# A change to a kernel

A Trainium2 kernel in Tile for eight cores. Each change is traced through the code before it is run; then its result is given, and at the end why.

## The inputs

From the reference program:

~~~python
kernel_name = 'mk_adj_ffn_d1_adj_r2_8df035'
_drawn_inputs = setup_float32
def setup_float32(seed: int=0):
    np.random.seed(seed)
    _w = jnp.asarray
    def _rec_inputs():
        import jax
        import jax.numpy as jnp
        _gk = jax.random.key(0)
        x = 4.136e-05 + 0.9999 * jax.random.normal(jax.random.fold_in(_gk, 1), (4096, 256), jnp.float32)
        _a = jax.random.bernoulli(jax.random.fold_in(_gk, 2), 0.000488281, (4096, 4096))
        _a = jnp.logical_or(_a, jnp.swapaxes(_a, -1, -2))
        _a = jnp.logical_or(_a, jnp.eye(4096, dtype=bool))
        _af = _a.astype(jnp.float32)
        adj = _af
        return (x, adj)
    x, adj = _rec_inputs()
    def _L0_gnn_setup():
        import jax, jax.numpy as jnp
        import numpy as np
        N = 8192
        D_IN = 256
        D_OUT = 256
        AVG_DEG = 32.0
        key = jax.random.key(0)
        k1, k2, k3, k4 = jax.random.split(key, 4)
        p = AVG_DEG / N
        adjacency = (jax.random.uniform(k1, (N, N)) < p).astype(jnp.float32)
        adjacency = jnp.maximum(adjacency, adjacency.T)
        node_degree = jnp.sum(adjacency, axis=1, keepdims=True) + 1.0
        x = jax.random.normal(k2, (N, D_IN), dtype=jnp.float32)
        W = jax.random.normal(k3, (D_IN, D_OUT), dtype=jnp.float32) * (1.0 / np.sqrt(D_IN))
        b = jax.random.normal(k4, (D_OUT,), dtype=jnp.float32) * 0.01
        return {'x': x, 'adjacency': adjacency, 'node_degree': node_degree, 'W': W, 'b': b}
    _L0_gnn_all = _L0_gnn_setup()
    _L0_gnn_in = {k: v for k, v in _L0_gnn_all.items() if k in ('W', 'b')}
    del _L0_gnn_all
    def _L0_ffn_setup():
        import jax, jax.numpy as jnp
        import numpy as np
        IN_DIM = 256
        HID = 512
        E = 16
        TOPK = 2
        key = jax.random.key(0)
        ks = jax.random.split(key, 8)
        s = 0.02
        x = jax.random.normal(ks[0], (4, 1024, IN_DIM), dtype=jnp.float32)
        Wr = jax.random.normal(ks[1], (IN_DIM, E), dtype=jnp.float32) * s
        br = jnp.zeros((E,), dtype=jnp.float32)
        W1 = jax.random.normal(ks[2], (E, IN_DIM, HID), dtype=jnp.float32) * s
        b1 = jnp.zeros((E, HID), dtype=jnp.float32)
        W2 = jax.random.normal(ks[3], (E, HID, IN_DIM), dtype=jnp.float32) * s
        b2 = jnp.zeros((E, IN_DIM), dtype=jnp.float32)
        return {'x': x, 'Wr': Wr, 'br': br, 'W1': W1, 'b1': b1, 'W2': W2, 'b2': b2}
    _L0_ffn_all = _L0_ffn_setup()
    _L0_ffn_in = {k: v for k, v in _L0_ffn_all.items() if k in ('Wr', 'br', 'W1', 'b1', 'W2', 'b2')}
    del _L0_ffn_all
    return {'x': x, 'adj': adj, 'L0_gnn_W': _L0_gnn_in['W'], 'L0_gnn_b': _L0_gnn_in['b'], 'L0_ffn_Wr': _L0_ffn_in['Wr'], 'L0_ffn_br': _L0_ffn_in['br'], 'L0_ffn_W1': _L0_ffn_in['W1'], 'L0_ffn_b1': _L0_ffn_in['b1'], 'L0_ffn_W2': _L0_ffn_in['W2'], 'L0_ffn_b2': _L0_ffn_in['b2']}
def setup_float32(seed=0):
    import zlib
    import numpy as np
    out = dict(_drawn_inputs(seed))
    spreads = {'L0_ffn_br': (0.0, 0.287), 'L0_ffn_b1': (0.0, 0.8), 'L0_ffn_b2': (0.0, 0.272)}
    factors = {'L0_gnn_b': 8.0}
    for name, (base, spread) in spreads.items():
        noise = np.random.default_rng([zlib.crc32(name.encode()), seed]).standard_normal(out[name].shape)
        drawn = base * np.exp(spread * noise) if base else spread * noise
        out[name] = jnp.asarray(drawn.astype(out[name].dtype))
    for name, factor in factors.items():
        out[name] = (out[name] * factor).astype(out[name].dtype)
    return out
def setup_inputs():
    return {k: jnp.asarray(v).astype(jnp.bfloat16) for k, v in setup_float32(0).items()}
~~~

## The kernel

This version passes the check below. Lines that stand in the diff are not repeated here, as marked.

~~~python
import concourse.bass as bass
import concourse.tile as tile
from concourse import mybir
from concourse.masks import make_identity
from concourse.libnrt import PhysicalAddress, get_dma_mask_from_physical, logical_to_physical_core_id
ALU = mybir.AluOpType
ACTF = mybir.ActivationFunctionType
BF = mybir.dt.bfloat16
FP16 = mybir.dt.float16
F32 = mybir.dt.float32
I32 = mybir.dt.int32
U32 = mybir.dt.uint32
U16 = mybir.dt.uint16
AX = mybir.AxisListType
PSUM = bass.MemoryType.PSUM
RG = [list(range(8))]
def input_shard_spec():
    s = ("core_a", "core_b", "hbm")
    return {"adj": (s, None)}
def kernel(tc, ins, outs):
    nc = tc.nc
    x, adj = ins["x"], ins["adj"]
    W, b = ins["L0_gnn_W"], ins["L0_gnn_b"]
    Wr, br = ins["L0_ffn_Wr"], ins["L0_ffn_br"]
    W1, b1, W2, b2 = ins["L0_ffn_W1"], ins["L0_ffn_b1"], ins["L0_ffn_W2"], ins["L0_ffn_b2"]
    out = outs[0]
    V, S, G, T = nc.vector, nc.scalar, nc.gpsimd, nc.tensor
# ... lines 28 to 33 stand in the diff
        W1sb = [sb.tile([128, 2, 512], BF, name=f"W1_{e}") for e in range(16)]
        W2sb = [sb.tile([128, 4, 256], BF, name=f"W2_{e}") for e in range(16)]
        Wsb = sb.tile([128, 2, 256], BF, name="Wsb")
        Wrsb = sb.tile([128, 2, 16], BF, name="Wrsb")
        bbc = sb.tile([128, 256], BF, name="bbc")
        brbc = sb.tile([128, 16], BF, name="brbc")
        b1sb = sb.tile([16, 512], BF, name="b1sb")
        b2sb = sb.tile([16, 256], BF, name="b2sb")
        nc.scalar.dma_start(out=Wsb[:], in_=W[:, :].rearrange("(r p) d -> p r d", p=128))
        nc.scalar.dma_start(out=Wrsb[:], in_=Wr[:, :].rearrange("(r p) e -> p r e", p=128))
        nc.scalar.dma_start(out=bbc[:], in_=b[:].partition_broadcast(128))
        nc.scalar.dma_start(out=brbc[:], in_=br[:].partition_broadcast(128))
        nc.scalar.dma_start(out=b1sb[:], in_=b1[:, :])
        nc.scalar.dma_start(out=b2sb[:], in_=b2[:, :])
        ident = sb.tile([128, 128], BF, name="ident")
        make_identity(nc, ident[:])
        ones = sb.tile([128, 128], BF, name="ones")
        V.memset(ones[:], 1.0)
        zeros = sb.tile([128, 512], BF, name="zeros")
        V.memset(zeros[:], 0.0)
        epst = sb.tile([128, 1], F32, name="epst")
        V.memset(epst[:], 1e-5)
        sq0 = sb.tile([128, 1], F32, name="sq0")
        S.activation(sq0[:], epst[:], ACTF.Sqrt)
        tri = sb.tile([128, 128], BF, name="tri")
        G.affine_select(out=tri[:], in_=ones[:], compare_op=ALU.is_gt, fill=0.0, base=0,
                        pattern=[[1, 128]], channel_multiplier=-1)
        def iota(shape, dt, pattern, base=0, cm=0, nm=""):
            t = sb.tile(shape, dt, name=nm)
            G.iota(t[:], pattern=pattern, base=base, channel_multiplier=cm, allow_small_or_imprecise_dtypes=True)
# ... lines 64 to 92 stand in the diff
            sd = wk.tile([128, n], F32, name="sd" + nm)
            rs = wk.tile([128, n], F32, name="rs" + nm, bufs=4)
            nmr = wk.tile([128, n], F32, name="nmr" + nm, bufs=4)
            S.activation(sd[:], mv[:, :, 1], ACTF.Sqrt, bias=epst[:], scale=1.0)
            V.reciprocal(rs[:], sd[:])
            V.scalar_tensor_tensor(nmr[:], mv[:, :, 0], -1.0, rs[:], op0=ALU.mult, op1=ALU.mult)
            return rs, nmr
# ... lines 100 to 105 stand in the diff
                nc.sync.dma_start(out=xr[:, c * 4:(c + 1) * 4, :],
                                  in_=x[c * 512:(c + 1) * 512, :].rearrange("(t p) d -> p t d", p=128))
            def ldA(it, c):
                nc.sync.dma_start_transpose(out=AT[it][:, c * 16:(c + 1) * 16, :],
                                            in_=adj[it * 128:(it + 1) * 128, c * 2048:(c + 1) * 2048])
            for c in range(4):
                ldx(c)
            ldA(0, 0)
            ldA(1, 0)
            ldx(4)
            ldx(5)
            ldA(2, 0)
            ldx(6)
            ldx(7)
# ... lines 120 to 125 stand in the diff
            degp = pp.tile([128, 4], F32, name="x")
            T.matmul(degp[:], zeros[:, 0:128], zeros[:, 0:4], start=True, stop=False, skip_group_check=True)
            wu = pp.tile([128, 512], F32, name="tp")
            for c in range(4):
                for k in range(4 if c < 3 else 12):
                    T.matmul(wu[:], zeros[:, 0:128], xr[:, c * 4:c * 4 + 2, :].rearrange("p t d -> p (t d)"), start=True, stop=True)
            def ln1(src, dst, n, stats, engs):
                mv = wk.tile([128, n, 2], F32, name="mv", bufs=4)
                for k in range(n):
                    if stats[k] == "S":
                        jk = wk.tile([128, 256], BF, name="jk")
                        e2 = wk.tile([128, 2], F32, name="e2")
                        S.activation(jk[:], src[:, k, :], ACTF.Square, scale=0.0625, accum_out=e2[:, 0:1])
                        S.activation(jk[:], src[:, k, :], ACTF.Identity, scale=1.0 / 256, accum_out=mv[:, k, 0:1])
                        V.tensor_tensor(e2[:, 1:2], mv[:, k, 0:1], mv[:, k, 0:1], op=ALU.mult)
                        V.tensor_tensor(mv[:, k, 1:2], e2[:, 0:1], e2[:, 1:2], op=ALU.subtract)
                        continue
                    st = wk.tile([128, 6], F32, name="st", bufs=4)
                    V.bn_stats(st[:], src[:, k, :])
                    V.bn_aggr(mv[:, k, :], st[:])
                rs, nmr = ln_coef(mv, n, "a")
                for k in range(n):
                    if engs[k] == "S":
                        S.activation(dst[:, k, :], src[:, k, :], ACTF.Identity, bias=nmr[:, k:k + 1], scale=rs[:, k:k + 1])
                    elif engs[k] == "G":
                        G.tensor_scalar(dst[:, k, :], src[:, k, :], rs[:, k:k + 1], nmr[:, k:k + 1], op0=ALU.mult, op1=ALU.add)
                    else:
                        V.tensor_scalar(dst[:, k, :], src[:, k, :], rs[:, k:k + 1], nmr[:, k:k + 1], op0=ALU.mult, op1=ALU.add)
            ln1(xo, xno, 4, "VVVV", "VVSS")
            for c in range(8):
                ln1(xr[:, c * 4:(c + 1) * 4, :], xn[:, c * 4:(c + 1) * 4, :], 4, "SVVV", "SGGV")
            def pre(it):
                xoT = pp.tile([128, 2, 128], BF, name="sm", bufs=2)
                for d in range(2):
                    T.transpose(xoT[:, d, :], xno[:, it, d * 128:(d + 1) * 128], ident[:])
                xoTs = wk.tile([128, 2, 128], BF, name="xoTs")
                S.copy(xoTs[:], xoT[:])
                zw = pp.tile([128, 256], F32, name="zp", bufs=2)
                for d in range(2):
                    T.matmul(zw[:], xoTs[:, d, :], Wsb[:, d, :], start=d == 0, stop=d == 1)
                V.tensor_tensor(zb[:, it, :], zw[:], bbc[:], op=ALU.add)
            plt = [pp.tile([128, 2, 2, 128], F32, name="pl", bufs=2) for _ in range(2)]
            for i in range(2):
                T.matmul(plt[i][:].rearrange("p a b c -> p (a b c)"), zeros[:, 0:128], zeros[:], start=True, stop=False,
                         skip_group_check=True)
            def agg(it, c):
                pl = plt[it // 2][:, it % 2, :, :]
                nz = fr.tile([128, 16, 128], BF, name="nz", bufs=2)
                V.tensor_scalar(nz[:], AT[it][:, c * 16:(c + 1) * 16, :], 0.0, None, op0=ALU.not_equal)
                for k in range(16):
                    jt = c * 16 + k
                    for d in range(2):
                        T.matmul(pl[:, d, :], xn[:, jt, d * 128:(d + 1) * 128], AT[it][:, jt, :], start=False,
                                 stop=c == 1 and k == 15, skip_group_check=True)
                    T.matmul(degp[:, it:it + 1], nz[:, k, :], ones[:, 0:1], start=False, stop=c == 1 and k == 15,
                             skip_group_check=True)
                if c == 0:
                    for d in range(2):
                        T.matmul(pl[:, d, :], xno[:, it, d * 128:(d + 1) * 128], ident[:], start=False, stop=False,
                                 skip_group_check=True)
                return pl
            def after(inst, prev):
                tc.add_manual_dep(inst.ins, prev.ins.name,
                                  mybir.DependencyInfo(mybir.DependencyClass.NoSync, mybir.DependencyReason.DATA),
                                  reason="order")
            marks = {}
            def keep_warm(n, prev):
                for _ in range(n):
                    after(T.matmul(acc[0][:, 0, :], zeros[:, 0:128], zeros[:, 0:256], start=True, stop=True,
                                   skip_group_check=True), prev)
            def post(it, pl):
                plT = wk.tile([128, 2, 128], BF, name="plT")
                S.copy(plT[:], pl[:])
                zp = pp.tile([128, 256], F32, name="zp", bufs=2)
                for d in range(2):
                    zi = T.matmul(zp[:], plT[:, d, :], Wsb[:, d, :], start=d == 0, stop=d == 1)
                if it == 3:
                    keep_warm(12, zi)
                    keep_warm(8, marks["rk2"])
                dg = wk.tile([128, 1], F32, name="dg")
                V.tensor_scalar(dg[:], degp[:, it:it + 1], 1.0, None, op0=ALU.max)
                V.reciprocal(dinv[:, it:it + 1], dg[:])
                z = wk.tile([128, 256], F32, name="z")
                V.scalar_tensor_tensor(z[:], zp[:], dinv[:, it:it + 1], zb[:, it, :], op0=ALU.mult, op1=ALU.add)
                x1 = wk.tile([128, 256], F32, name="x1")
                marks[f"x{it}"] = V.scalar_tensor_tensor(x1[:], z[:], 0.0, xo[:, it, :], op0=ALU.max, op1=ALU.add)
                st = wk.tile([128, 6], F32, name="st", bufs=4)
                V.bn_stats(st[:], x1[:])
                mv = wk.tile([128, 1, 2], F32, name="mvb")
                V.bn_aggr(mv[:, 0, :], st[:])
                h2 = h2a[:, it, :]
                sd = wk.tile([128, 1], F32, name="sdb")
                S.activation(sd[:], mv[:, :, 1], ACTF.Sqrt, bias=epst[:], scale=1.0)
                if it == 3:
                    rs = wk.tile([128, 1], F32, name="rsb")
                    V.reciprocal(rs[:], sd[:])
                    marks["h3"] = V.tensor_scalar(h2, x1[:], mv[:, 0, 0:1], rs[:], op0=ALU.subtract, op1=ALU.mult)
                else:
                    rs = wk.tile([128, 1], F32, name="rsb")
                    nm = wk.tile([128, 1], F32, name="nmrb")
# ... lines 226 to 232 stand in the diff
                    T.transpose(tp[:, r, :], h2[:, r * 128:(r + 1) * 128], ident[:])
                h2T = wk.tile([128, 2, 128], BF, name="h2T")
                S.copy(h2T[:], tp[:])
                lp = pp.tile([128, 16], F32, name="sm", bufs=2)
                for r in range(2):
                    li = T.matmul(lp[:], h2T[:, r, :], Wrsb[:, r, :], start=r == 0, stop=r == 1)
                if it == 3:
                    keep_warm(9, li)
                V.tensor_tensor(lg[:, it, :], lp[:], brbc[:], op=ALU.add)
                V.max(mx[:, it, :], lg[:, it, :])
                mi = wk.tile([128, 8], U32, name="mi", bufs=4)
                V.max_index(mi[:], mx[:, it, :], lg[:, it, :])
                V.tensor_tensor(oh[:, it, :, :], ie16[:].unsqueeze(1).to_broadcast([128, 2, 16]),
                                mi[:, 0:2].unsqueeze(2).to_broadcast([128, 2, 16]), op=ALU.is_equal)
                rk = pp.tile([128, 16], F32, name="tp")
                for c in range(2):
                    T.matmul(rk[:], tri[:], oh[:, it, c, :], start=c == 0, stop=it == 0 and c == 1)
                for j in range(it):
                    for c in range(2):
                        marks[f"rk{it}"] = T.matmul(rk[:], ones[:], oh[:, j, c, :], start=False,
# ... lines 253 to 272 stand in the diff
            S.copy(b1T[:], bt[:])
            for it in range(4):
                pre(it)
            for it in range(4):
                agg(it, 0)
            acc = []
            for it in range(4):
                if it == 3:
                    pl3 = agg(it, 1)
                    acc.append(pp.tile([128, 2, 256], F32, name="pl", bufs=2))
                    post(it, pl3)
                else:
                    post(it, agg(it, 1))
# ... lines 286 to 334 stand in the diff
                             start=it == 0, stop=it == 3)
                if r == 1:
# ... lines 337 to 350 stand in the diff
                hp = pp.tile([128, 4, 2, 64], F32, name="zp", bufs=2)
                x_ = xg[i, "s"]
                for t in range(k):
                    for m in range(4):
                        for r in range(2):
                            T.matmul(hp[:, m, t, :], tiles[2 * i + t][0][:, r, m * 128:(m + 1) * 128],
# ... lines 357 to 369 stand in the diff
                k = ntl(i)
                yp = pp.tile([128, 2, 2, 64], F32, name="sm", bufs=2)
                for t in range(k):
                    for r in range(2):
# ... lines 374 to 380 stand in the diff
                ypt[i] = yT
            def tr(i):
# ... lines 383 to 396 stand in the diff
                    T.matmul(acc[it // 2][:, it % 2, :], Ct[i][:, it * 128:(it + 1) * 128], ot[i][:], start=False,
                             stop=i == NP - 1 and it % 2 == 1, skip_group_check=True)
            def ldst(ks):
                for k in ks:
                    ekr = nc.values_load(eki[0:1, k:k + 1], engines=SP, min_val=0, max_val=15)
                    nc.sync.dma_start(out=Wk[k][0][:], in_=W1[bass.ds(ekr, 1), :, :].rearrange("a (r p) h -> p (a r) h", p=128))
                    nc.sync.dma_start(out=Wk[k][1][:], in_=W2[bass.ds(ekr, 1), :, :].rearrange("a (r p) h -> p (a r) h", p=128))
            with tc.manual_schedule(engines={mybir.EngineType.PE, mybir.EngineType.Activation}):
# ... lines 405 to 416 stand in the diff
                V.tensor_tensor(sel[:], ex[:], Ma[:], op=ALU.mult)
                sm = sb.tile([128, 4], F32, name="sm_")
# ... lines 419 to 478 stand in the diff
                                     skip_group_check=True)
# ... lines 480 to 487 stand in the diff
                        w2m(i)
                    if i == 1:
                        ct = pp.tile([16, 4, 128], BF, name="tp")
                        for it in range(4):
                            T.transpose(ct[:, it, :], cb[:, it, :], ident[:])
                        S.copy(cbT[:], ct[:])
                    if i == 3:
                        E = sb.tile([16, 16], BF, name="E")
                        V.tensor_scalar(E[:], ek[0:16, :], ipart[0:16, :], None, op0=ALU.is_equal)
                        bk = pp.tile([128, 4, 16], F32, name="tp")
# ... lines 498 to 520 stand in the diff
            for h in range(2):
                nc.scalar.dma_start(out=out[h * 256:(h + 1) * 256, :].rearrange("(q p) d -> p q d", p=128), in_=res[h][:])
            with tc.collective(replica_groups=RG, shared_outs=[e_[:] for e_ in every], sems=2) as cc:
                for arm in tc.SwitchCoreId([mybir.EngineType.Pool], n=256):
                    rank = arm.logical % 8
                    first = arm.logical - rank
                    def phys(r):
                        return logical_to_physical_core_id(first + r, arm.node_id_4)
                    if not rank:
                        cc.wait_entry_barrier(synchronizes=[e_[:] for e_ in every])
                    for h in range(2):
                        if rank:
                            dst = PhysicalAddress.from_phys(phys(0), node_id=arm.node_id_4)
                            cc.remote_dma(every[h][:, rank - 1, :], res[h][:].rearrange("p q d -> p (q d)"),
                                          remote_sem=cc.sems[h], pid=dst.pnc, routing_id=dst.rid,
                                          dma_engine_mask=get_dma_mask_from_physical(int(arm) % 128, phys(0)))
                        else:
                            n = sum(bin(get_dma_mask_from_physical(phys(r), int(arm) % 128)).count("1") for r in range(1, 8))
                            cc.wait_inc(cc.sems[h], n, acquire=[every[h][:]])
            for h in range(2):
                with nc.allow_non_contiguous_dma(reason="rows of 512 bytes"):
                    for q in range(2):
                        (nc.sync if h else nc.scalar).dma_start(
                            out=out[512:4096, :].rearrange("(r h q p) d -> h q p r d", r=7, h=2, q=2, p=128)[h, q],
                            in_=every[h][:, :, q * 256:(q + 1) * 256])
~~~

## The check

Each version is built for the chip and then run in the instruction-level simulator with its race detector on. The run must end, and the outputs must be finite and agree with the reference within bounds. A version can fail by a data race, a semaphore race, a deadlock, NaN or inf, wrong values, a read of memory that it has not written, or a refusal by the build. The simulator fills memory that was never written with NaN and refuses most reads of bytes that still belong to an earlier tile. Tile gives a tile its slot at its first write; tiles of one tag take their slots in the order in which the code first writes them, while other ready work may be reordered; a deadlock over slots is found when the kernel is built.

## Change 1, to the kernel above

~~~diff
--- before.py
+++ after.py
@@ -28,6 +28,8 @@
     pid = nc.partition_id()
     SP = [mybir.EngineType.SP]
     NOV = 15
+    NP = 16
+    NB = 8
     with tc.sbuf_pool(name="sb", bufs=1) as sb, tc.tile_pool(name="wk", bufs=2) as wk:
         xo = sb.tile([128, 4, 256], BF, name="xo")
         nc.scalar.dma_start(out=xo[:], in_=x[bass.ds(pid * 512, 512), :].rearrange("(t p) d -> p t d", p=128))
@@ -64,29 +66,29 @@
             return t
         ie16 = iota([128, 16], U32, [[1, 16]], nm="ie16")
         it64 = iota([128, 64], FP16, [[1, 64]], base=1, nm="it64")
-        itov = iota([128, NOV * 64], FP16, [[1, NOV * 64]], base=1, nm="itov")
         it512 = iota([128, 512], FP16, [[1, 512]], nm="it512")
         ipart = iota([128, 1], F32, [[0, 1]], cm=1, nm="ipart")
+        z16 = sb.tile([128, 16], F32, name="z16")
+        V.memset(z16[:], 0.0)
         thr = iota([128, 7], F32, [[64, 7]], base=64, nm="thr")
         kk = iota([128, 16], F32, [[1, 16]], nm="kk")
-        vals = sb.tile([128, 4, 5], BF, name="vals")
-        G.iota(vals[:, :, 0:1], pattern=[[0, 4], [0, 1]], base=0, channel_multiplier=1, allow_small_or_imprecise_dtypes=True)
-        G.iota(vals[:, :, 1:2], pattern=[[128, 4], [0, 1]], base=0, channel_multiplier=0, allow_small_or_imprecise_dtypes=True)
-        ess = sb.tile([128, 8], F32, name="ess")
-        G.iota(ess[0:64, :], pattern=[[2, 8]], base=0, channel_multiplier=0, allow_small_or_imprecise_dtypes=True)
-        G.iota(ess[64:128, :], pattern=[[2, 8]], base=1, channel_multiplier=0, allow_small_or_imprecise_dtypes=True)
+        i128 = iota([128, 128], FP16, [[1, 128]], nm="i128")
+        tokc = iota([128, 4], F32, [[128, 4]], cm=1, nm="tokc")
+        e64 = iota([128, 16], F32, [[64, 16]], base=-1, nm="e64")
+        k2 = iota([128, 16], F32, [[-64, 16]], base=960, nm="k2")
         h2d = nc.dram_tensor("h2d", [512, 256], BF)
-        xno = sb.tile([128, 4, 256], BF, name="xno")
+        every = [sb.tile([128, 7, 512], BF, name=f"every{h}") for h in range(2)]
+        od = nc.dram_tensor("od", [NB * 128 + 1, 256], BF)
+        nc.scalar.dma_start(out=od[NB * 128:NB * 128 + 1, :], in_=zeros[0:1, 0:256])
         h2a = sb.tile([128, 4, 256], BF, name="h2a")
         xb = sb.tile([128, 4, 256], F32, name="xb")
-        zb = sb.tile([128, 4, 256], F32, name="zb")
         dinv = sb.tile([128, 4], F32, name="dinv")
         Ma = sb.tile([128, 4, 16], BF, name="Ma")
         oh = sb.tile([128, 4, 2, 16], BF, name="oh")
         lg = sb.tile([128, 4, 16], F32, name="lg")
         mx = sb.tile([128, 4, 8], F32, name="mx")
         R1 = sb.tile([128, 4, 16], FP16, name="R1")
-        Pst = sb.tile([128, 4, 1024], BF, name="Pst")
+        Pst = sb.tile([128, 4, 512], BF, name="Pst")
         b1T = sb.tile([128, 4, 16], F32, name="b1T")
         cbT = sb.tile([16, 4, 128], BF, name="cbT")
         def ln_coef(mv, n, nm):
@@ -100,6 +102,8 @@
         with tc.tile_pool(name="pp", bufs=1, space=PSUM) as pp:
           with tc.tile_pool(name="fr", bufs=1) as fr:
             xr = fr.tile([128, 32, 256], BF, name="xr")
+            zb = fr.tile([128, 4, 256], F32, name="zb")
+            xno = fr.tile([128, 4, 256], BF, name="xno")
             xn = fr.tile([128, 32, 256], BF, name="xn")
             AT = [fr.tile([128, 32, 128], BF, name=f"AT{i}") for i in range(4)]
             def ldx(c):
@@ -120,6 +124,8 @@
             ldA(3, 0)
             for it in range(4):
                 ldA(it, 1)
+            for h in range(2):
+                G.memset(every[h][:], 0.0)
             for e in range(16):
                 nc.sync.dma_start(out=W1sb[e][:], in_=W1[e, :, :].rearrange("(r p) h -> p r h", p=128))
                 nc.sync.dma_start(out=W2sb[e][:], in_=W2[e, :, :].rearrange("(r p) h -> p r h", p=128))
@@ -226,7 +232,7 @@
                     V.reciprocal(rs[:], sd[:])
                     V.scalar_tensor_tensor(nm[:], mv[:, :, 0], -1.0, rs[:], op0=ALU.mult, op1=ALU.mult)
                     S.activation(h2, x1[:], ACTF.Identity, bias=nm[:], scale=rs[:])
-                nc.sync.dma_start(out=h2d[it * 128:(it + 1) * 128, :], in_=h2)
+                G.dma_start(out=h2d[it * 128:(it + 1) * 128, :], in_=h2)
                 G.tensor_tensor(xb[:, it, :], x1[:], h2, op=ALU.add)
                 tp = pp.tile([128, 2, 128], BF, name="sm", bufs=2)
                 for r in range(2):
@@ -253,20 +259,18 @@
                                                     stop=j == it - 1 and c == 1)
                 V.tensor_tensor(Ma[:, it, :], oh[:, it, 0, :], oh[:, it, 1, :], op=ALU.add)
                 V.scalar_tensor_tensor(R1[:, it, :], rk[:], 1.0, Ma[:, it, :], op0=ALU.add, op1=ALU.mult)
-                G.tensor_copy(vals[:, it, 2:3], mi[:, 0:1])
             def mkP(it):
                 if it < 2:
-                    df = fr.tile([128, 1024], BF, name="df", bufs=1)
-                    G.tensor_tensor(df[:].rearrange("p (e s) -> p e s", e=16),
-                                    it64[:].unsqueeze(1).to_broadcast([128, 16, 64]),
-                                    R1[:, it, :].unsqueeze(2).to_broadcast([128, 16, 64]), op=ALU.subtract)
+                    df = fr.tile([128, 512], BF, name="df", bufs=1)
+                    G.tensor_tensor(df[:].rearrange("p (e s) -> p e s", e=8),
+                                    it64[:].unsqueeze(1).to_broadcast([128, 8, 64]),
+                                    R1[:, it, 0:8].unsqueeze(2).to_broadcast([128, 8, 64]), op=ALU.subtract)
                     after(V.tensor_scalar(Pst[:, it, :], df[:], 0.0, None, op0=ALU.is_equal), marks["x3" if it == 0 else "h3"])
                     return
-                ne = 4
-                for e in range(0, 16, ne):
-                    V.tensor_tensor(Pst[:, it, e * 64:(e + ne) * 64].rearrange("p (e s) -> p e s", e=ne),
-                                    it64[:].unsqueeze(1).to_broadcast([128, ne, 64]),
-                                    R1[:, it, e:e + ne].unsqueeze(2).to_broadcast([128, ne, 64]), op=ALU.is_equal)
+                for e in range(0, 8, 4):
+                    V.tensor_tensor(Pst[:, it, e * 64:(e + 4) * 64].rearrange("p (e s) -> p e s", e=4),
+                                    it64[:].unsqueeze(1).to_broadcast([128, 4, 64]),
+                                    R1[:, it, e:e + 4].unsqueeze(2).to_broadcast([128, 4, 64]), op=ALU.is_equal)
             bt = pp.tile([128, 4, 16], BF, name="tp")
             for m in range(4):
                 T.transpose(bt[:, m, :], b1sb[:, m * 128:(m + 1) * 128], ident[0:16, 0:16])
@@ -286,49 +290,21 @@
             for it in range(4):
                 mkP(it)
           with tc.tile_pool(name="stg", bufs=1, reuse_waits="tile") as sg:
-            Pov = sg.tile([128, 4, NOV * 64], BF, name="Pov")
-            Wk = [(sg.tile([128, 2, 512], BF, name=f"w1k{k}"), sg.tile([128, 4, 256], BF, name=f"w2k{k}")) for k in range(11)] \
-                + [(W1sb[k], W2sb[k]) for k in range(NOV - 11)]
+            Wk = [(sg.tile([128, 2, 512], BF, name=f"w1k{k}"), sg.tile([128, 4, 256], BF, name=f"w2k{k}")) for k in range(13)] \
+                + [(W1sb[k], W2sb[k]) for k in range(NOV - 13)]
             tiles = [(W1sb[e], W2sb[e]) for e in range(16)] + Wk
-            every = [sg.tile([128, 7, 512], BF, name=f"every{h}") for h in range(2)]
-            for h in range(2):
-                G.memset(every[h][:], 0.0)
             acc.append(pp.tile([128, 2, 256], F32, name="pl", bufs=2))
             for i in range(2):
                 T.matmul(acc[i][:].rearrange("p a b -> p (a b)"), zeros[:, 0:128], zeros[:], start=True, stop=False,
                          skip_group_check=True)
             b1k = sb.tile([128, 4, 16], F32, name="b1k")
-            def meta(P, ng, ntile, es, nm):
-                tw = pp.tile([128, 8, 5], F32, name="tp")
-                for g in range(ng):
-                    n = min(128, ntile * 64 - g * 128)
-                    for it in range(4):
-                        T.matmul(tw[0:n, g, :], P[:, it, g * 128:g * 128 + n], vals[:, it, :], start=it == 0, stop=it == 3)
-                tws = sb.tile([128, 8, 5], F32, name="tws" + nm)
-                if ntile % 2:
-                    V.tensor_copy(tws[:, 0:ng - 1, :], tw[:, 0:ng - 1, :])
-                    V.tensor_copy(tws[0:64, ng - 1, :], tw[0:64, ng - 1, :])
-                    V.memset(tws[64:128, ng - 1, :], 0.0)
-                else:
-                    V.tensor_copy(tws[:], tw[:])
-                toki = sb.tile([128, 8], U32, name="toki" + nm)
-                V.tensor_tensor(toki[:], tws[:, :, 0], tws[:, :, 1], op=ALU.add)
-                tok = sb.tile([128, 8], F32, name="tok" + nm)
-                V.tensor_tensor(tok[:], tws[:, :, 0], tws[:, :, 1], op=ALU.add)
-                w = sb.tile([128, 8], F32, name="w" + nm)
-                V.tensor_tensor(w[:], tws[:, :, 2], es[:], op=ALU.is_equal)
-                V.tensor_tensor(w[:], w[:], tws[:, :, 3], op=ALU.mult)
-                V.tensor_tensor(w[:], w[:], tws[:, :, 4], op=ALU.add)
-                return tok, w, toki
             xg, xd, hst, ypt, ot, Ct = {}, {}, {}, {}, {}, {}
-            NP = 16
             ntl = lambda i: 1 if i == NP - 1 else 2
-            meta_r = {}
             def gather(G_, r):
                 if r == 0:
                     xg[G_] = pp.tile([128, 2, 256], F32, name="x")
                     for h in range(2):
-                        xg[2 * G_ + h, "s"] = wk.tile([128, 2, 128], BF, name="xg", bufs=4)
+                        xg[2 * G_ + h, "s"] = sg.tile([128, 2, 128], BF, name="xg", bufs=4)
                 xgp = xg[G_]
                 for it in range(4):
                     T.matmul(xgp[:, r, :], h2a[:, it, r * 128:(r + 1) * 128], Pst[:, it, G_ * 256:G_ * 256 + 256],
@@ -337,14 +313,14 @@
                     for h in range(2):
                         S.copy(xg[2 * G_ + h, "s"][:], xgp[:, :, h * 128:(h + 1) * 128])
             def fetch(i):
-                xd[i] = sg.tile([128, 256], BF, name="xd", bufs=6)
+                xd[i] = sg.tile([128, 256], BF, name="xd", bufs=12)
                 G.indirect_dma_start(xd[i][:], None, h2d[:, :],
-                                     bass.IndirectOffsetOnAxis(ap=meta_r[i // 8][2][:, i % 8:i % 8 + 1], axis=0))
+                                     bass.IndirectOffsetOnAxis(ap=toki[:, i:i + 1], axis=0))
             def trx(i):
                 xp = pp.tile([128, 2, 128], BF, name="x")
                 for r in range(2):
                     T.transpose(xp[:, r, :], xd[i][:, r * 128:(r + 1) * 128], ident[:])
-                xg[i, "s"] = wk.tile([128, 2, 128], BF, name="xg", bufs=4)
+                xg[i, "s"] = sg.tile([128, 2, 128], BF, name="xg", bufs=4)
                 V.tensor_copy(xg[i, "s"][:], xp[:])
             def w1(i):
                 k = ntl(i)
@@ -357,13 +333,13 @@
                                      x_[:, r, t * 64:t * 64 + 64], start=r == 0, stop=r == 1)
                 bT = b1T if i < 8 else b1k
                 g = i % 8
-                hb = wk.tile([128, 4, 2, 64], F32, name="hb")
+                hb = sg.tile([128, 4, 2, 64], F32, name="hb", bufs=2)
                 V.tensor_tensor(hb[:, :, 0:k, :], hp[:, :, 0:k, :],
                                 bT[:, :, g * 2:g * 2 + k].unsqueeze(3).to_broadcast([128, 4, k, 64]), op=ALU.add)
                 hst[i] = hb
             def gel(i):
                 k = ntl(i)
-                hs = wk.tile([128, 4, 2, 64], BF, name="hs")
+                hs = sg.tile([128, 4, 2, 64], BF, name="hs", bufs=2)
                 S.activation(hs[:, :, 0:k, :], hst[i][:, :, 0:k, :], ACTF.Gelu)
                 hst[i] = hs
             def w2m(i):
@@ -374,7 +350,7 @@
                         for m in range(4):
                             T.matmul(yp[:, r, t, :], tiles[2 * i + t][1][:, m, r * 128:(r + 1) * 128],
                                      hst[i][:, m, t, :], start=m == 0, stop=m == 3)
-                yT = wk.tile([128, 2, 128], BF, name="yT")
+                yT = sg.tile([128, 2, 128], BF, name="yT", bufs=2)
                 if k == 1:
                     V.memset(yT[:, :, 64:128], 0.0)
                 S.copy(yT[:, :, 0:k * 64].rearrange("p r (t s) -> p r t s", s=64), yp[:, :, 0:k, :])
@@ -383,14 +359,19 @@
                 tp = pp.tile([128, 2, 128], BF, name="tp")
                 for r in range(2):
                     T.transpose(tp[:, r, :], ypt[i][:, r, :], ident[:])
-                o = wk.tile([128, 256], BF, name="o", bufs=4)
+                if i < NB:
+                    if i % 2 == 0:
+                        ot[i] = ot[i + 1] = sg.tile([128, 2, 256], BF, name="o2", bufs=2)
+                    S.copy(ot[i][:, i % 2, :].rearrange("p (r d) -> p r d", r=2), tp[:])
+                    if i % 2 == 1:
+                        nc.scalar.dma_start(out=od[(i - 1) * 128:(i + 1) * 128, :].rearrange("(h p) d -> p h d", p=128), in_=ot[i][:])
+                    return
+                o = sg.tile([128, 256], BF, name="o", bufs=4)
                 S.copy(o[:].rearrange("p (r d) -> p r d", r=2), tp[:])
                 ot[i] = o
             def mkC(i):
-                tok, w, _ = meta_r[i // 8]
-                g = i % 8
-                C = wk.tile([128, 512], BF, name="C", bufs=3)
-                V.tensor_scalar(C[:], it512[:], tok[:, g:g + 1], w[:, g:g + 1], op0=ALU.is_equal, op1=ALU.mult)
+                C = sg.tile([128, 512], BF, name="C", bufs=3)
+                V.tensor_scalar(C[:], it512[:], tw[:, 0, i:i + 1], tw[:, 1, i:i + 1], op0=ALU.is_equal, op1=ALU.mult)
                 Ct[i] = C
             def comb(i):
                 for it in range(4):
@@ -405,12 +386,71 @@
                 cp = pp.tile([128, 16], F32, name="tp")
                 for j in range(4):
                     T.matmul(cp[:], ones[:], Ma[:, j, :], start=j == 0, stop=j == 3)
+                cmp = wk.tile([128, 16, 7], F32, name="cmp")
+                V.tensor_tensor(cmp[:], cp[:].unsqueeze(2).to_broadcast([128, 16, 7]),
+                                thr[:].unsqueeze(1).to_broadcast([128, 16, 7]), op=ALU.is_gt)
+                nov = sb.tile([128, 16], F32, name="nov")
+                V.reduce_sum(nov[:], cmp[:], axis=AX.X)
+                inc_ = sb.tile([128, 16], F32, name="inc_")
+                V.tensor_tensor_scan(inc_[:], nov[:], z16[:], 0.0, op0=ALU.add, op1=ALU.add)
+                obm = sb.tile([128, 16], F32, name="obm")
+                V.tensor_tensor(obm[:], inc_[:], nov[:], op=ALU.subtract)
+                V.scalar_tensor_tensor(obm[:], obm[:], 64.0, k2[:], op0=ALU.mult, op1=ALU.add)
+                t1 = sb.tile([128, 4, 16], F32, name="t1")
+                V.tensor_tensor(t1[:], R1[:], e64[:].unsqueeze(1).to_broadcast([128, 4, 16]), op=ALU.add)
+                av = sb.tile([128, 4, 16], F32, name="av")
+                V.scalar_tensor_tensor(av[:], R1[:], 64.0, obm[:].unsqueeze(1).to_broadcast([128, 4, 16]), op0=ALU.is_gt, op1=ALU.mult)
+                V.tensor_tensor(av[:], av[:], t1[:], op=ALU.add)
+                a1 = sb.tile([128, 4, 2, 16], F32, name="a1")
+                V.tensor_tensor(a1[:], av[:].unsqueeze(2).to_broadcast([128, 4, 2, 16]), oh[:], op=ALU.mult)
+                sl = sb.tile([128, 8], F32, name="sl")
+                V.reduce_sum(sl[:], a1[:].rearrange("p a b e -> p (a b) e"), axis=AX.X)
+                si = sb.tile([128, 8], U32, name="si")
+                V.tensor_copy(si[:], sl[:])
+                sa = sb.tile([128, 8], U32, name="sa")
+                V.tensor_scalar(sa[:], si[:], 7, None, op0=ALU.logical_shift_right)
+                sbi = sb.tile([128, 8], U32, name="sbi")
+                V.tensor_scalar(sbi[:], si[:], 127, None, op0=ALU.bitwise_and)
+                sbf = sb.tile([128, 8], F32, name="sbf")
+                V.tensor_copy(sbf[:], sbi[:])
+                Bh = sg.tile([128, 8, 128], FP16, name="Bh")
+                Ah = sb.tile([128, 8, 16], FP16, name="Ah")
+                AV = sb.tile([128, 2, 8, 16], FP16, name="AV")
+                V.tensor_tensor(Ah[:], ie16[:].unsqueeze(1).to_broadcast([128, 8, 16]),
+                                sa[:].unsqueeze(2).to_broadcast([128, 8, 16]), op=ALU.is_equal)
+                V.tensor_tensor(AV[:, 0, :, :].rearrange("p (t c) e -> p t (c e)", c=2),
+                                Ah[:].rearrange("p (t c) e -> p t (c e)", c=2),
+                                tokc[:].unsqueeze(2).to_broadcast([128, 4, 32]), op=ALU.mult)
+                for k in range(8):
+                    V.tensor_scalar(Bh[:, k, :], i128[:], sbf[:, k:k + 1], None, op0=ALU.is_equal)
                 nlg = sb.tile([128, 4, 16], F32, name="nlg")
                 V.tensor_tensor(nlg[:], lg[:], mx[:, :, 0:1].to_broadcast([128, 4, 16]), op=ALU.subtract)
                 ex = sb.tile([128, 4, 16], F32, name="ex")
                 S.activation(ex[:], nlg[:], ACTF.Exp)
                 gl = sb.tile([128, 1], F32, name="gl")
                 S.activation(gl[:], ex[:, 0, 0:1], ACTF.Gelu)
+                gather(0, 0)
+                gather(0, 1)
+                w1(0)
+                gel(0)
+                tw = sb.tile([128, 2, 16], F32, name="tw")
+                toki = sb.tile([128, 16], U32, name="toki")
+                def meta(v):
+                    mp = pp.tile([128, 16], F32, name="tp")
+                    for k in range(8):
+                        T.matmul(mp[:], Bh[:, k, :], AV[:, v, k, :], start=k == 0, stop=k == 7)
+                    if v == 0:
+                        V.tensor_copy(toki[:], mp[:])
+                    V.tensor_copy(tw[:, v, :], mp[:])
+                ekc = sg.tile([128, 16, 16], F32, name="ekc", bufs=2)
+                V.tensor_tensor(ekc[:], inc_[:].unsqueeze(1).to_broadcast([128, 16, 16]),
+                                kk[:].unsqueeze(2).to_broadcast([128, 16, 16]), op=ALU.is_le)
+                ek = sb.tile([128, 16], F32, name="ek")
+                V.reduce_sum(ek[:], ekc[:], axis=AX.X)
+                V.tensor_scalar(ek[:], ek[:], 15.0, None, op0=ALU.min)
+                eki = sb.tile([128, 16], I32, name="eki")
+                V.tensor_copy(eki[:], ek[:])
+                ldst(range(13))
                 Z = sb.tile([128, 4], F32, name="Z")
                 V.reduce_sum(Z[:], ex[:], axis=AX.X)
                 sel = sb.tile([128, 4, 16], F32, name="sel")
@@ -419,60 +459,26 @@
                 V.reduce_sum(sm[:], sel[:], axis=AX.X)
                 den = sb.tile([128, 4], F32, name="den")
                 V.scalar_tensor_tensor(den[:], Z[:], 1e-9, sm[:], op0=ALU.mult, op1=ALU.max)
-                rd = sb.tile([128, 4], F32, name="rd")
-                V.reciprocal(rd[:], den[:])
+                wt = sb.tile([128, 4, 2], F32, name="wt")
+                V.reciprocal(wt[:, :, 0], den[:])
+                V.scalar_tensor_tensor(wt[:, :, 1], sm[:], -1.0, wt[:, :, 0], op0=ALU.add, op1=ALU.mult)
                 cb = sb.tile([128, 4, 16], BF, name="cb")
-                V.tensor_tensor(cb[:], sel[:], rd[:].unsqueeze(2).to_broadcast([128, 4, 16]), op=ALU.mult)
-                w2 = sb.tile([128, 4], F32, name="w2")
-                V.scalar_tensor_tensor(w2[:], sm[:], -1.0, rd[:], op0=ALU.add, op1=ALU.mult)
-                V.tensor_copy(vals[:, :, 4], w2[:])
-                V.tensor_tensor(vals[:, :, 3], rd[:], w2[:], op=ALU.subtract)
-                gather(0, 0)
-                gather(0, 1)
-                w1(0)
-                gel(0)
-                cmp = wk.tile([128, 16, 7], F32, name="cmp")
-                V.tensor_tensor(cmp[:], cp[:].unsqueeze(2).to_broadcast([128, 16, 7]),
-                                thr[:].unsqueeze(1).to_broadcast([128, 16, 7]), op=ALU.is_gt)
-                nov = sb.tile([128, 16], F32, name="nov")
-                V.reduce_sum(nov[:], cmp[:], axis=AX.X)
-                inc_ = sb.tile([128, 16], F32, name="inc_")
-                z16 = sb.tile([128, 16], F32, name="z16")
-                V.memset(z16[:], 0.0)
-                V.tensor_tensor_scan(inc_[:], nov[:], z16[:], 0.0, op0=ALU.add, op1=ALU.add)
-                ekc = wk.tile([128, 16, 16], F32, name="ekc")
-                V.tensor_tensor(ekc[:], inc_[:].unsqueeze(1).to_broadcast([128, 16, 16]),
-                                kk[:].unsqueeze(2).to_broadcast([128, 16, 16]), op=ALU.is_le)
-                ek = sb.tile([128, 16], F32, name="ek")
-                V.reduce_sum(ek[:], ekc[:], axis=AX.X)
-                V.tensor_scalar(ek[:], ek[:], 15.0, None, op0=ALU.min)
-                eki = sb.tile([128, 16], I32, name="eki")
-                V.tensor_copy(eki[:], ek[:])
-                obm = sb.tile([128, 16], F32, name="obm")
-                V.tensor_tensor(obm[:], inc_[:], nov[:], op=ALU.subtract)
-                V.tensor_scalar(obm[:], obm[:], 64.0, -64.0, op0=ALU.mult, op1=ALU.add)
-                av = sb.tile([128, 4, 16], F32, name="av")
-                V.tensor_tensor(av[:], R1[:], obm[:].unsqueeze(1).to_broadcast([128, 4, 16]), op=ALU.add)
-                V.scalar_tensor_tensor(av[:], R1[:], 64.0, av[:], op0=ALU.is_gt, op1=ALU.mult)
-                a1 = sb.tile([128, 4, 16], F32, name="a1")
-                V.tensor_tensor(a1[:], av[:], oh[:, :, 0, :], op=ALU.mult)
-                q = sb.tile([128, 2, 4], F32, name="q")
-                V.reduce_sum(q[:, 0, :], a1[:], axis=AX.X)
-                qa = sb.tile([128, 4], F32, name="qa")
-                V.reduce_sum(qa[:], av[:], axis=AX.X)
-                V.tensor_tensor(q[:, 1, :], qa[:], q[:, 0, :], op=ALU.subtract)
-                ldst(range(11))
+                V.tensor_tensor(cb[:], sel[:], wt[:, :, 0:1].to_broadcast([128, 4, 16]), op=ALU.mult)
+                V.tensor_tensor(AV[:, 1, :, :], Ah[:], wt[:].rearrange("p t c -> p (t c)").unsqueeze(2).to_broadcast([128, 8, 16]),
+                                op=ALU.mult)
+                sg_i = sb.tile([128, 8], U32, name="sg_i")
+                V.tensor_scalar(sg_i[:], si[:], NB * 128, None, op0=ALU.min)
                 for i in range(NP + 1):
                     if i + 1 < NP:
                         w1(i + 1)
                     if 0 < i:
                         tr(i - 1)
                     if i == 0:
-                        meta_r[0] = meta(Pst, 8, 16, ess, "s")
+                        meta(0)
+                        for k in range(4, NP):
+                            fetch(k)
                     if i + 1 < NP:
                         gel(i + 1)
-                    if i == 2:
-                        ldst(range(11, NOV))
                     if i == 3:
                         for it in range(4):
                             T.matmul(acc[it // 2][:, it % 2, :], cbT[:, it, :], b2sb[:], start=False, stop=False,
@@ -480,8 +486,9 @@
                     if i == 0:
                         gather(1, 0)
                         gather(1, 1)
-                        for k in range(4, 8):
-                            fetch(k)
+                    if i == 1:
+                        meta(1)
+                        ldst(range(13, NOV))
                     if 2 <= i < NP - 2:
                         trx(i + 2)
                     if i < NP:
@@ -498,23 +505,18 @@
                         for m in range(4):
                             T.matmul(bk[:, m, :], b1sb[:, m * 128:(m + 1) * 128], E[:], start=True, stop=True)
                         V.tensor_copy(b1k[:], bk[:])
-                        eso = sb.tile([128, 8], F32, name="eso")
-                        e2 = ek[:].rearrange("p (g t) -> p g t", t=2)
-                        V.tensor_copy(eso[0:64, :], e2[0:64, :, 0])
-                        V.tensor_copy(eso[64:128, :], e2[64:128, :, 1])
-                    if i == 4:
-                        meta_r[1] = meta(Pov, 8, NOV, eso, "o")
-                    if 4 <= i < 12:
-                        fetch(i + 4)
-                    if i < NP:
+                    if NB <= i < NP:
                         mkC(i)
-                    if i < 4:
-                        P2 = sg.tile([128, NOV * 64], BF, name="P2", bufs=2)
-                        V.tensor_scalar(Pov[:, i, :], itov[:], q[:, 0, i:i + 1], None, op0=ALU.is_equal)
-                        V.tensor_scalar(P2[:], itov[:], q[:, 1, i:i + 1], None, op0=ALU.is_equal)
-                        (G if i < 2 else V).tensor_tensor(Pov[:, i, :], Pov[:, i, :], P2[:], op=ALU.add)
-                    if 0 < i:
+                    if NB < i:
                         comb(i - 1)
+                    if i == NB:
+                        for it in range(4):
+                            for c in range(2):
+                                yg = sg.tile([128, 256], BF, name="yg", bufs=8)
+                                G.indirect_dma_start(yg[:], None, od[:, :],
+                                                     bass.IndirectOffsetOnAxis(ap=sg_i[:, it * 2 + c:it * 2 + c + 1], axis=0))
+                                V.scalar_tensor_tensor(xb[:, it, :], yg[:], wt[:, it, c:c + 1], xb[:, it, :],
+                                                       op0=ALU.mult, op1=ALU.add)
             res = [sb.tile([128, 2, 256], BF, name=f"res{i}") for i in range(2)]
             for it in range(4):
                 V.tensor_tensor(res[it // 2][:, it % 2, :], acc[it // 2][:, it % 2, :], xb[:, it, :], op=ALU.add)
~~~

### Trace

1. The diff, hunk by hunk.
   - `NP = 16` moves up and `NB = 8` is new.
   - Constants: `itov`, `vals` and `ess` go; `i128`, `tokc`, `e64` and `k2` come; `z16` moves up; `every` moves to `sb`; DRAM `od` has 1025 rows; `Pst` shrinks to 512 columns.
   - `zb` and `xno` move to `fr`; the `every` memsets move up.
   - The `h2d` store moves from `nc.sync` to `G`.
   - `mkP` covers 8 experts.
   - `sg` holds 13 `Wk` pairs; the old `meta` goes.
   - `fetch` uses `toki`, with 12 `xd` slots. `xg`, `hb`, `hs`, `yT`, `o` and `C` move to `sg`.
   - `tr` stores tiles below 8 to `od`; `mkC` reads `tw`.
   - Slot arithmetic, the new `meta`, `wt` and `sg_i` are added.
   - The loop changes where meta, ldst, fetch, mkC and comb run, and adds `yg` gathers from `od`.

2. Slot numbers. `t1 = R1 + 64e - 1`. For expert 3, rank 1, this is 192, the first slot of its main tile. When `R1 > 64`, `obm = 64*(inc-nov) + 960 - 64e` is added. At R1 = 65 with no earlier overflow the sum is 65 + 959 = 1024, the first overflow slot; at R1 = 129 it is 1088. The last of 15 overflow tiles ends at 1024 + 960 - 1 = 1983. All values are exact in F32. `oh` picks one expert per choice, so `sl` column `it*2+c` is that choice's slot.

3. Splitting and inverting. `sa = si >> 7` is at most 15, within `ie16`; `sbi = si & 127` matches `i128`. The operands are U32, and the Trainium skill's page on DVE scalar operands says bit-vector shifts and ANDs work on raw bits exactly. `meta` forms `mp[p,g]` as the sum of `Bh[tok,k,p]*AV[tok,v,k,g]`, which is the token at slot `g*128+p`. `tokc` is `it*128+p`, at most 511, exact in FP16. Does the flattening agree? `AV[:,0]` groups `(t c) e` to `t (c e)`, and `tokc` broadcasts over 32, so both choices of tile t get its token. An empty slot gives token 0 with weight 0: finite, and it contributes nothing.

4. Weights. The old code gave rd to the first choice and `(sm-1)*rd` to the second. Now `wt[:,:,0]` is the reciprocal of `den`, and `wt[:,:,1]` is `(sm-1)` times it. The same numbers reach `AV[:,1]`, and `cb` uses `wt[:,:,0:1]`. They match.

5. Main path. Is `Pst` read past column 511? `gather` takes `G_*256` to `+256` with G_ = 0 and 1 only, which gives tiles 0 to 3. Tiles 4 to 15 come from `fetch(k)` for k in 4..15: twelve writes into twelve `xd` slots, none recycled. `trx(i+2)` for i = 2..13 consumes 4 to 15. `xg` has four slots: `trx(4)` at i = 2 takes tile 0's slot, whose reader `w1(0)` is already issued in PE order. That closes.

6. `od`. Tiles 0..7 are written in pairs: `tr(1)` stores rows 0 to 255, and `tr(7)` stores rows 768 to 1023. `tr(i-1)` runs at trip i, so `tr(7)` is at i = 8, ahead of the `i == NB` gather in code order. Row 1024 is stored early from `zeros`, after its memset in the code. `sg_i = min(si, 1024)` sends every overflow choice to the zero row and stays within 1025 rows. Does anything order the DRAM store with the gather? `h2d`, an `nc.dram_tensor` written by one queue and read by an indirect DMA with `[:, :]`, relies on the same access tracking, and Tile emits a semaphore wait for that read-after-write. `o2` halves are both written before the pair's store.

7. `h2d` is now stored from `G` and fetched from `G`. The Trainium skill's DMA page says two DMAs on one queue are not ordered, so a completion wait is needed. The store and the indirect read are separate traced instructions on the same tensor, and their dependency is a DMA-completion dependency rather than Pool program order. The DMA-SW processors have their own clocks, so the wait is emitted. Closed.

8. Overflow weights. `Wk[13]` and `Wk[14]` alias `W1sb[0..1]` and `W2sb[0..1]`. `ldst(range(13, NOV))` is at i = 1. The last readers, `w1(0)` and `w2m(0)`, are before the loop and in trip 0, so the DMA's write-after-read wait is on earlier code. `tiles[29]` is read by `w1(14)` and `tiles[30]` by `w1(15)`, where k = 1. `b1k` for overflow comes from `bk` at i = 3, before `w1(8)` at i = 7.

9. Slots under the fixed PE and ACT order. Tag `tp` has one buffer: `cp` (read by `cmp`, now early), `mp` at trip 0, then at trip 1 `tr(0)`, `mp` and `ct`. `mp` is freed by V copies that need nothing later from PE. Does meta(0) wait on V work that needs a later PE step? `Bh` and `AV[:,0]` come from `cp`, `R1` and `oh`, all earlier. `AV[:,1]` needs `wt`, from `ex`, whose Exp precedes in ACT order. No cycle forms. `x` alternates gather and trx in program order. `hb`, `hs` and `yT` keep two buffers. `yg` has eight for eight gathers.

10. Combination. `comb(i-1)` runs for i = 9..16, tiles 8..15; `mkC` covers 8..15 and `o` exists for those. `acc` was started by the zero matmul, takes the `cbT` term at i = 3, and its stop is at tile 15. `xb` gets the eight `yg` terms before the final add in code order.

11. Space. `fr` is 32768 for xr and xn, 32768 AT, 8192 nz, 4096 zb, 2048 xno, 1024 df: 80896 bytes. `sg` is 53248 Wk, 6144 xd, 2048 xg, 4096 hb, 2048 hs, 1024 yT, 2048 o2, 2048 o, 3072 C, 2048 Bh, 2048 ekc, 4096 yg: 83968. The old larger phase was `fr` at 75776, so growth is 8192. `wk` loses about 16 KiB; `sb` gains 14336 and a few KiB of small tiles but loses about 12 KiB. The net is a fall.

12. Legality and leftovers. `a1` has three free dimensions, as does the `hb` add; the Trainium skill's SBUF page gives the operand as a 4-D layout. Pool work touches no PSUM. The printed uses of `vals`, `itov`, `rd`, `q`, `meta_r`, `Pov` and `ess` go with their definitions. `every` is zeroed on each core before the collective's entry barrier in code order.

13. Forecast: no fault was found. The riskiest new access is the indirect read of `od`; it closes on `tr(i - 1)` standing ahead of `if i == NB:` and on the `min` against `NB * 128` with the zero row stored. A pass is expected.

Verdict before the run: it passes the check (chance of passing: 80 in 100).

### Result

The version passed the check.

## Why change 1 passed

A near version read memory that it had not written, or went out of bounds:

~~~text
concourse.bass_interp.WorkerFailure: Worker process crashed during simulation: 1 (exit code 1), 2 (exit code 1), 3 (exit code 1), 4 (exit code 1), 5 (exit code 1), 6 (exit code 1), 7 (exit code 1), 8 (exit code 1)
Worker 1 raised RuntimeError: Attempt to read data for sbuf tensor tw_1321 (id: 269) accessed memory that's uninitialized
(The other workers' errors are in this exception's `raised`, and on stderr.)
~~~

From that version to this one:

~~~diff
--- before.py
+++ after.py
@@ -30,5 +30,5 @@
     NOV = 15
     NP = 16
-    NB = 0
+    NB = 8
     with tc.sbuf_pool(name="sb", bufs=1) as sb, tc.tile_pool(name="wk", bufs=2) as wk:
         xo = sb.tile([128, 4, 256], BF, name="xo")
@@ -79,4 +79,6 @@
         h2d = nc.dram_tensor("h2d", [512, 256], BF)
         every = [sb.tile([128, 7, 512], BF, name=f"every{h}") for h in range(2)]
+        od = nc.dram_tensor("od", [NB * 128 + 1, 256], BF)
+        nc.scalar.dma_start(out=od[NB * 128:NB * 128 + 1, :], in_=zeros[0:1, 0:256])
         h2a = sb.tile([128, 4, 256], BF, name="h2a")
         xb = sb.tile([128, 4, 256], F32, name="xb")
@@ -465,4 +467,6 @@
                 V.tensor_tensor(AV[:, 1, :, :], Ah[:], wt[:].rearrange("p t c -> p (t c)").unsqueeze(2).to_broadcast([128, 8, 16]),
                                 op=ALU.mult)
+                sg_i = sb.tile([128, 8], U32, name="sg_i")
+                V.tensor_scalar(sg_i[:], si[:], NB * 128, None, op0=ALU.min)
                 for i in range(NP + 1):
                     if i + 1 < NP:
@@ -506,4 +510,12 @@
                     if NB < i:
                         comb(i - 1)
+                    if i == NB:
+                        for it in range(4):
+                            for c in range(2):
+                                yg = sg.tile([128, 256], BF, name="yg", bufs=8)
+                                G.indirect_dma_start(yg[:], None, od[:, :],
+                                                     bass.IndirectOffsetOnAxis(ap=sg_i[:, it * 2 + c:it * 2 + c + 1], axis=0))
+                                V.scalar_tensor_tensor(xb[:, it, :], yg[:], wt[:, it, c:c + 1], xb[:, it, :],
+                                                       op0=ALU.mult, op1=ALU.add)
             res = [sb.tile([128, 2, 256], BF, name=f"res{i}") for i in range(2)]
             for it in range(4):
~~~

The place most easily broken is the table `tw`, which is filled in two halves at different trips. `meta(0)`, under `if i == 0:`, writes `tw[:, 0, :]`. `meta(1)`, under `if i == 1:`, writes `tw[:, 1, :]`. Its only printed reader is `mkC(i)`, which takes `tw[:, 0, i:i + 1]` and `tw[:, 1, i:i + 1]`.

With `NB = 8` the guard `if NB <= i < NP:` first calls `mkC` at trip 8, seven trips after `meta(1)` in code order. Both halves then have a writer ahead of the reader, and Tile makes the read wait for that write.

In the near version `NB = 0` lets the same guard call `mkC(0)` at trip 0. `meta(0)` has been traced by then, but `meta(1)` comes only in trip 1, so `tw[:, 1, 0:1]` has no earlier write to wait for. The message names the `tw` tensor and uninitialized memory. It names no instruction, but `mkC(0)` is the only printed reader that early.

The deciding rule is the check's: memory never written is NaN, and most reads of it, this one among them, are refused. Tile orders a read only after writes that the code has already made.

On a chip. No chip run of this version is shown, and a pass in the simulator leaves that open.

The trace in hindsight. The forecast was right. Step 10 came nearest to the decisive place with "`mkC` covers 8..15 and `o` exists for those", and step 13 named a different access as the riskiest. Step 3 worked out what `meta` computes, but no step set the trip of `meta(1)`, 1, against the first trip of `mkC`, 8, so the `tw` hazard was closed only by implication. One phrase is false: step 9's "`x` alternates gather and trx", since both gathers (before the loop and at trip 0) come before the first `trx` at trip 2; the order still closes. The pass settles, in the build and the simulator, the doubts of steps 6 and 7 about DRAM stores and gathers, the slot order of step 9 and the space of step 11. Step 11's net fall rests on rounded `wk` and `sb` figures.

To carry over. When a change fills a table in parts at different loop trips and a constant sets the first trip of its reader, list the trip that writes each part and compare it with the reader's first trip under that constant.
